# A change to a kernel

A Trainium2 kernel in raw Bass. Each change is traced through the code before it is run; then its result is given, and at the end why.

## The inputs

From the reference program:

~~~python
kernel_name = 'mk_xattn_ffn_d1_seqx_r8_11b690'
~~~

The reference program's inputs, by name, type and shape:

~~~text
x: float32 [64, 128, 128]
ctx_1024: float32 [64, 77, 128]
L0_xattn_Wk: float32 [128, 128]
L0_xattn_Wv: float32 [128, 128]
L0_xattn_bv: float32 [128]
L0_xattn_Wq: float32 [128, 128]
L0_xattn_bq: float32 [128]
L0_xattn_Wo: float32 [128, 128]
L0_xattn_bo: float32 [128]
L0_ffn_w1s: float32 [128, 512]
L0_ffn_w2s: float32 [128, 512]
L0_ffn_w3s: float32 [512, 128]
L0_ffn_W1: float32 [8, 128, 512]
L0_ffn_W2: float32 [8, 128, 512]
L0_ffn_W3: float32 [8, 512, 128]
L0_ffn_Wg: float32 [128, 8]
~~~

## The kernel

This version passes the check below. Parts that the changes do not touch are left out, as marked.

~~~python
from collections import namedtuple
from contextlib import ExitStack
import numpy as np
import concourse.bass as bass
from concourse import mybir
F32 = mybir.dt.float32
F32R = mybir.dt.float32r
BF16 = mybir.dt.bfloat16
I32 = mybir.dt.int32
ALU = mybir.AluOpType
ACT = mybir.ActivationFunctionType
AX = mybir.AxisListType
P = 128
B, K, D = 64, 77, 128
G = 4
NG = B // G
E, F = 8, 512
NK = F // P
TOK = B * P
R = 2 * P
# ... lines 21 to 23 left out
ROW = 2 * D + 1
PAD_TILES = TOK // R + 1
LIST_TILES = E * PAD_TILES + 1
RING = 8
PERIOD = 4
ENTRIES = PERIOD * SINGLES
STAGES = 4
LATE = 4
# ... lines 32 to 36 left out
UP_BANKS = ((0, 4), (2, 3))
T_BANKS = (7, 1)
LAST_BANKS = (1, 5, 6, 7)
NOWHERE = 4 * TOK
QUOTA = (0,) * 2 + (4,) * 10 + (3,) * 4
HALVES = (2,) * 4 + (1,) * 8 + (0,) * 4
Step = namedtuple("Step", "n lap slot")
def step(h, off, ring):
    lap, slot = divmod(off, ring)
    return Step(h * ring + off, h + lap, slot)
def is_single(t):
    return t.slot % PERIOD == PERIOD - 1 or isinstance(t.n, int) and t.n == TILES - 1
def entry(t):
    return ENTRIES - 1 if isinstance(t.n, int) and t.n == TILES - 1 else t.n
def landed(slot, laps):
    return (16 if slot % PERIOD == PERIOD - 1 else 32) * laps
def later_than(s, k):
    return not isinstance(s.n, int) or s.n >= k
def chunks(i):
    first = sum(QUOTA[:i])
    return range(first, first + QUOTA[i])
def halves(i):
    first = sum(HALVES[:i])
# ... lines 60 to 62 left out
def xattn_moe(nc, x, ctx_t, keys_in, values_in, w1s, w2s, w3s, W1, W2, W3, out):
# ... lines 64 to 67 left out
    with ExitStack() as stack:
# ... lines 69 to 72 left out
        bank = [stack.enter_context(nc.psum_tensor(f"bank{i}", [P, 512], F32)) for i in range(6)]
# ... lines 74 to 76 left out
        w3 = sb("w3", [P, (E + 1) * NK * D])
# ... lines 78 to 83 left out
        xh = [sb(f"xh{i}", [P, R], F32R) for i in range(2)]
        xl = [sb(f"xl{i}", [P, R], F32R) for i in range(2)]
# ... lines 86 to 96 left out
        ident = identwg[:, 0:P]
# ... lines 98 to 100 left out
        pad_i = sb("pad_i", [1, E], I32)
# ... lines 102 to 117 left out
        te = sb("te", [1, ENTRIES], I32)
        to = sb("to", [1, ENTRIES], I32)
        with ExitStack() as early:
            def eb(name, shape, dt=F32):
                return early.enter_context(nc.sbuf_tensor(name, shape, dt))
            raw = [eb(f"raw{i}", [P, F]) for i in range(2)]
# ... lines 124 to 158 left out
            stage = [eb(f"stage{i}", [P, G * ROW]) for i in range(STAGES)]
        w12_t = [sb(f"w12_t{i}", [P, 4 * F], F32R) for i in range(2)]
        ws_raw = sg[1][:, 0:2 * F]
# ... lines 162 to 164 left out
        def pair_entries(table):
            return table[:, :].rearrange("p (c s) -> p c s", s=PERIOD)[:, 0:PAIRS // (PERIOD - 1), 0:PERIOD - 1]
        def single_entries(table):
            return table[:, :].rearrange("p (c s) -> p c s", s=PERIOD)[:, :, PERIOD - 1]
        spent = res[:, :, :].rearrange("p b d -> p (b d)")
        w3_t = [spent[:, i * F:(i + 1) * F] for i in range(2)]
        row_in = [spent[:, 2 * F + i * 2 * ROW:2 * F + (i + 1) * 2 * ROW].rearrange("p (j c) -> p j c", j=2)
                  for i in range(RING)]
        y_part = spent[:, 0:LATE * G * D]
        out_at = 2 * F + RING * 2 * ROW
        pair_out = [t[:, i * R:(i + 1) * R] for t in row_buf for i in range(2)]
        single_out = [spent[:, out_at + i * D:out_at + (i + 1) * D] for i in range(RING // PERIOD)]
        row_out = [single_out[i // PERIOD] if i % PERIOD == PERIOD - 1 else pair_out[i - i // PERIOD]
                   for i in range(RING)]
        ge = sge
        gg = [sg[1][:, i * NK * R:(i + 1) * NK * R] for i in range(2)]
# ... lines 181 to 184 left out
        names = """keys_loaded values_loaded wshared_loaded w3_loaded w3s_loaded
# ... lines 186 to 191 left out
        n2_ready n2T_ps hi_ready lo_ready gate_ps up_ps gelu_done inner_ready down_ps acc_ready
        id_staged zero_acc lists_full pads_ready tiles_ready padded
        xT_ps x_hi x_ready s_turn_ps w12_copied w3_copied r_up_ps r_gelu r_inner r_down_ps r_out
        y_read y_based last_down last_out y_stored
        act_passed dve_passed pool_passed""".split()
        S = {n: sem(n) for n in names}
        T = namedtuple("Sems", names)(**S)
# ... lines 199 to 201 left out
        listed = [sem(f"listed{i}") for i in range(STAGES)]
        tile_loaded = [sem(f"tile_loaded{i}") for i in range(RING)]
        scattered = [sem(f"scattered{i}") for i in range(RING)]
# ... lines 205 to 207 left out
            return slice(g * G, (g + 1) * G)
        def pair(g, q):
            return res[:, g * G + 2 * q:g * G + 2 * q + 2, :].rearrange("p b d -> p d b")
        def staged(g):
            return stage[g % STAGES][:, :].rearrange("p (g c) -> p g c", g=G)
        def laps(g, ring):
            return g // ring + 1
        def score_bank(g):
            return bank[1] if g == 1 else bank[4]
        def tile(h, off):
            return step(h, off, RING)
        def t_ahead(t, k):
            lap, slot = divmod(t.slot + k, RING)
# ... lines 221 to 226 stand in the diff
            return SINGLES - 1 if t.slot % PERIOD != PERIOD - 1 else t.lap * (RING // PERIOD) + t.slot // PERIOD
        first = RING + 2
        loops = (TILES - 2 - first) // RING
        def run_routed(eng, slot):
            for s in range(-1, first):
                slot(step(0, s, RING), s)
            with eng.Fori(0, loops) as h:
                for u in range(RING):
                    slot(tile(h, first + u), None)
            for s in range(first + loops * RING, TILES):
                slot(tile(0, s), s)
        def carry(eng, passed):
            eng.sem_inc(passed, 1)
        block = stack.enter_context(nc.Block())
        @block.sync
        def _(sp):
            def load_x(g):
                if g >= 2:
                    sp.wait_ge(T.stats1, g - 1)
                sp.dma_start(res[:, group(g), :], x_v[:, group(g), :]).then_inc(x_loaded[g % 2], 16)
            def load_ctx(g):
                if g >= 2:
                    sp.wait_ge(T.v_ps, g - 1)
                sp.dma_start(cxT[g % 2][:, :], ctx_t[:, g * G * K:(g + 1) * G * K]).then_inc(cx_loaded[g % 2], 16)
            def load_half(n):
                if n >= 2:
                    sp.wait_ge(T.half_split, n - 1)
                src = (W1, W2)[n % 2]
                sp.dma_start(raw[n % 2][:, :], src[n // 2, :, :]).then_inc(raw_loaded[n % 2], 16)
# ... lines 256 to 259 left out
            for dst, src in ((0, w1s), (1, w2s)):
                sp.dma_start(ws_raw[:, dst * F:(dst + 1) * F], src).then_inc(T.wshared_loaded, 16)
            sp.dma_start(w3[:, E * NK * D:].rearrange("p (s d) -> p s d", d=D),
# ... lines 263 to 265 left out
                load_half(n)
            for i in range(NG):
                if i + 2 < NG:
                    if i >= 1:
                        load_x(i + 2)
                    load_ctx(i + 2)
                for n in halves(i):
                    if n >= 2:
                        load_half(n)
            sp.dma_start(w3[:, 0:E * NK * D].rearrange("p (s d) -> p s d", d=D),
                         W3.rearrange("e (k p) d -> p (e k) d", p=P)).then_inc(T.w3_loaded, 16)
            def pad(row):
                sp.dma_start(rows[bass.ds(row, P), :], padding[:, :]).then_inc(T.padded, 16)
# ... lines 279 to 292 stand in the diff
                    sp.dma_start(row_in[t.slot][:, 0, :], rows[bass.ds(row, P), :]).then_inc(tile_loaded[t.slot], 16)
# ... lines 294 to 302 stand in the diff
            for k in range(TILES // RING * RING, TILES):
                load_tile(tile(0, k))
            for r in range(RING):
                sp.wait_ge(scattered[r], landed(r, TILES // RING) + (16 if r == (TILES - 1) % RING else 0))
            cut = (LATE - 1) * G * D
            first, last = slice((NG - LATE) * G, (NG - 1) * G), slice((NG - 1) * G, NG * G)
            sp.dma_start(y_part[:, cut:].rearrange("p (b d) -> p b d", d=D), out_v[:, last, :]).then_inc(T.y_read, 16)
            sp.wait_ge(T.y_read, 16)
            sp.dma_start(y_part[:, 0:cut].rearrange("p (b d) -> p b d", d=D), out_v[:, first, :]).then_inc(T.y_read, 16)
            sp.wait_ge(T.y_based, 2)
            sp.dma_start(out_v[:, first, :], y_part[:, 0:cut].rearrange("p (b d) -> p b d", d=D)
                         ).then_inc(T.y_stored, 16)
            def store(j, n):
                at = cut + j * D
                sp.wait_ge(T.last_out, j + n)
                sp.dma_start(out_v[:, (NG - 1) * G + j:(NG - 1) * G + j + n, :],
# ... lines 319 to 321 left out
            sp.wait_ge(T.y_stored, 4 * 16)
        @block.gpsimd
        def _(pool):
            def const(ins):
                ins.then_inc(T.pool_consts, 1)
            const(nc.gpsimd.memset(ident, 0.0))
# ... lines 328 to 331 left out
            for g in range(G):
                const(nc.gpsimd.iota(start_b[:, g, :], [[PAD_TILES * R // P, E]], base=0, channel_multiplier=0,
# ... lines 334 to 337 left out
            nc.gpsimd.affine_select(out=ident, in_=ident, compare_op=ALU.not_equal, fill=1.0, base=0,
                                    pattern=[[-1, P]], channel_multiplier=1).then_inc(T.consts, 1)
            def rstd1(g):
                pool.wait_ge(T.stats1, g + 1)
                nc.gpsimd.tensor_scalar(ve1[g % 2][:, :], st1[g % 2][:, :, 2], 1.0 / D, EPS, ALU.mult, ALU.add
# ... lines 343 to 347 left out
                nc.gpsimd.tensor_tensor(nt1[g % 2][:, :], st1[g % 2][:, :, 1], rs1[g % 2][:, :], ALU.mult
                                        ).then_inc(T.nt1_ready, 1)
                nc.gpsimd.tensor_tensor(std1[g % 4][:, :], ve1[g % 2][:, :], rs1[g % 2][:, :], ALU.mult
                                        ).then_inc(T.std1_ready, 1)
                pool.wait_ge(T.nt1_ready, g + 1)
                nc.gpsimd.tensor_scalar(nb1[g % 2][:, :], nt1[g % 2][:, :], -1.0, 1.0, ALU.mult, ALU.add
                                        ).then_inc(T.nb1_ready, 1)
            def norm1(g):
# ... lines 356 to 358 left out
                for j in range(G):
                    last = nc.gpsimd.tensor_scalar(b4(xn[g % 2][:, :])[:, j, :], res[:, g * G + j, :],
                                                   rs1[g % 2][:, j:j + 1], nb1[g % 2][:, j:j + 1], ALU.mult, ALU.add)
# ... lines 362 to 373 left out
            const(nc.gpsimd.iota(start_e[:, :], [[PAD_TILES * R, E]], base=0, channel_multiplier=0,
# ... lines 375 to 380 left out
            def split(n):
                base = n // 2 * 4 * F + n % 2 * 2 * F
                hi = w12[:, base:base + F]
                pool.wait_ge(raw_loaded[n % 2], 16 * laps(n, 2))
                nc.gpsimd.tensor_copy(hi, raw[n % 2][:, :]).then_inc(T.half_hi, 1)
                pool.wait_ge(T.half_hi, n + 1)
                nc.gpsimd.tensor_tensor(w12[:, base + F:base + 2 * F], raw[n % 2][:, :], hi.bitcast(F32), ALU.subtract
                                        ).then_inc(T.half_split, 1)
            def rstd2(g):
                pool.wait_ge(T.stats2, g + 1)
                nc.gpsimd.tensor_scalar(ve2[g % 2][:, :], st2[g % 2][:, :, 2], 1.0 / D, EPS, ALU.mult, ALU.add
# ... lines 392 to 395 left out
            def number_rows(g):
                if g >= STAGES:
                    pool.wait_ge(listed[g % STAGES], G * 16 * laps(g - STAGES, STAGES))
# ... lines 399 to 402 left out
            def to_lists(g):
# ... lines 404 to 406 left out
                else:
                    pool.wait_ge(T.acc_ready, g + 1)
                pool.wait_ge(T.pos_ready, g + 1)
                pool.wait_ge(T.n2_ready, g + 1)
                for j in range(G):
                    nc.gpsimd.indirect_dma_start(
                        rows, bass.IndirectOffsetOnAxis(ap=pos[g % 4][:, j:j + 1], axis=0),
                        stage[g % STAGES][:, j * ROW:(j + 1) * ROW], None, bounds_check=E * PAD_TILES * R - 1,
                        oob_is_err=False).then_inc(listed[g % STAGES], 16)
# ... lines 416 to 442 left out
            def slot(t, s):
                if t_has(s, 0):
                    for j in range(1 if is_single(t) else 2):
                        pool.wait_ge(T.r_out, 2 * t.n + j + 1)
                        carry(pool, T.pool_passed)
                        nc.gpsimd.indirect_dma_start(
                            out_rows, bass.IndirectOffsetOnAxis(ap=row_in[t.slot][:, j, 2 * D:ROW].bitcast(I32), axis=0),
                            row_out[t.slot][:, j * D:(j + 1) * D], None, bounds_check=TOK - 1, oob_is_err=False
                        ).then_inc(scattered[t.slot], 16)
            run_routed(pool, slot)
        @block.scalar
        def _(act):
# ... lines 455 to 484 left out
            def gelu(n):
                act.wait_ge(T.gate_ps, n + 1)
                if n >= 2:
                    act.wait_ge(T.inner_ready, n - 1)
                nc.scalar.activation(sge[n % 2][:, :], bank[2][:, :], ACT.Gelu).then_inc(T.gelu_done, 1)
# ... lines 490 to 522 left out
            for i in range(2, NG):
# ... lines 524 to 526 left out
                for n in chunks(i)[0:2]:
                    gelu(n)
                evac_values(i)
                for n in chunks(i)[2:3]:
                    gelu(n)
# ... lines 532 to 535 left out
                for n in chunks(i)[3:]:
                    gelu(n)
            for n in range(NK * (NG - 3), NK * (NG - 2)):
                gelu(n)
            evac_hi(NG - 1)
            for k in range(2):
                gelu(NK * (NG - 2) + k)
            def copy_w12(t, w, e):
                if w == 0 and later_than(t, 2):
                    act.wait_ge(T.r_up_ps, 2 * (t.n - 1))
                    carry(act, T.act_passed)
                nc.scalar.copy(w12_t[t.slot % 2][:, w * 2 * F:(w + 1) * 2 * F],
                               w12[:, bass.ds(e * (4 * F) + w * 2 * F, 2 * F)].bitcast(F32)
                               ).then_inc(T.w12_copied, 1)
            def r_gelu(t, half):
                act.wait_ge(T.r_up_ps, 2 * t.n + half + 1)
                if later_than(t, 1):
                    act.wait_ge(T.r_inner, 2 * t.n - 1 + half)
                nc.scalar.activation(ge[half][:, :], bank[UP_BANKS[half][0]][:, :], ACT.Gelu
                                     ).then_inc(T.r_gelu, 2 if is_single(t) else 1)
# ... lines 556 to 580 stand in the diff
            for k in range(NK):
                gelu(NK * (NG - 1) + k)
            act.wait_ge(T.last_out, 3)
            at = ((LATE - 1) * G + 2) * D
            act.dma_start(out_v[:, (NG - 1) * G + 2, :], y_part[:, at:at + D]).then_inc(T.y_stored, 16)
        @block.vector
        def _(dve):
            def stats1(g):
                dve.wait_ge(x_loaded[g % 2], 16 * laps(g, 2))
                if g >= 2:
                    dve.wait_ge(T.nt1_ready, g - 1)
                for q in range(2):
                    last = nc.vector.bn_stats(st1[g % 2][:, 2 * q:2 * q + 2, :].rearrange("p b c -> p (b c)"), pair(g, q))
                last.then_inc(T.stats1, 1)
            def residual(g):
                dve.wait_ge(T.att_ps, g + 1)
                dve.wait_ge(T.rsum_ready, g + 1)
                for j in range(G):
                    at = j // 2 * 512 + j % 2 * VC
                    last = nc.vector.scalar_tensor_tensor(res[:, g * G + j, :], xy[:, at:at + D], rsm[g % 2][:, j:j + 1],
                                                          res[:, g * G + j, :], ALU.mult, ALU.add)
                last.then_inc(T.res_ready, 1)
            def att_logits(g):
                dve.wait_ge(T.lgx_ready, g + 1)
                sums = pr[:, :].rearrange("p (g c) -> p g c", g=G)[:, :, K:SC]
                nc.vector.tensor_tensor(lgw[:, :, :], lgx[g % 2][:, :, :], sums.to_broadcast([P, G, E]), ALU.mult
# ... lines 607 to 610 left out
                nc.vector.tensor_tensor(lg[:, :, :].rearrange("p (h j) e -> p h j e", h=2),
                                        lgw[:, :, :].rearrange("p (h j) e -> p h j e", h=2), at_x, ALU.add
# ... lines 613 to 624 left out
            def choose(g):
# ... lines 626 to 629 left out
                nc.vector.tensor_tensor(is_best[:, :, :], is_best[:, :, :],
                                        weight[:, :].unsqueeze(1).to_broadcast([P, G, E]), ALU.mult
# ... lines 632 to 640 left out
            def norm2(g):
                dve.wait_ge(T.rstd2, g + 1)
                if g >= STAGES:
                    dve.wait_ge(listed[g % STAGES], G * 16 * laps(g - STAGES, STAGES))
                for j in range(G):
                    last = nc.vector.tensor_scalar(staged(g)[:, j, D:2 * D], res[:, g * G + j, :], st2[g % 2][:, j, 1:2],
                                                   rs2[g % 2][:, j:j + 1], ALU.subtract, ALU.mult)
                last.then_inc(T.n2_ready, 1)
            def maxima(g):
# ... lines 650 to 653 left out
                nc.vector.tensor_tensor(lgx[g % 2][:, :, :], sc[:, :, K:KC],
                                        std1[g % 4][:, :].unsqueeze(2).to_broadcast([P, G, E]), ALU.mult
# ... lines 656 to 660 left out
            def positions(g):
                dve.wait_ge(T.ranks_ps, g + 1)
                nc.vector.tensor_tensor(at_row[:, :, :], bank[5][:, 0:G * E].rearrange("p (g e) -> p g e", g=G),
                                        oh[g % 2][:, :, :], ALU.mult).then_inc(T.ranks_read, 1)
                dve.wait_ge(T.ranks_read, g + 1)
                nc.vector.tensor_reduce(pos_f[:, :], at_row[:, :, :], AX.X, ALU.add).then_inc(T.pos_summed, 1)
                dve.wait_ge(T.pos_summed, g + 1)
                nc.vector.tensor_copy(pos[g % 4][:, :], pos_f[:, :]).then_inc(T.pos_ready, 1)
            def low(g):
                dve.wait_ge(T.hi_ready, g + 1)
                nc.vector.tensor_tensor(slo[g % 2], bank[7], shi[g % 2].bitcast(F32), ALU.subtract
                                        ).then_inc(T.lo_ready, 1)
            def inner(n, slot=None):
                s, k = divmod(n, NK)
                dve.wait_ge(T.gelu_done, n + 1)
                dve.wait_ge(T.up_ps, n + 1)
                if k == 0 and 2 <= s < NG - 1:
                    dve.wait_ge(T.down_ps, s - 1)
                into = sg[s % 2 if slot is None else slot]
                nc.vector.tensor_tensor(into[:, k * 512:(k + 1) * 512], sge[n % 2][:, :], bank[3][:, :], ALU.mult
                                        ).then_inc(T.inner_ready, 1)
            def accumulate(g):
                dve.wait_ge(T.down_ps, g + 1)
                into = res[:, group(g), :] if is_late(g) else staged(g)[:, :, 0:D]
                nc.vector.tensor_tensor(into, res[:, group(g), :], b4(bank[1][:, :]), ALU.add).then_inc(T.acc_ready, 1)
            stats1(0)
            dve.wait_ge(T.fold_k_ps, 1)
            nc.vector.tensor_reduce(qsum[:, :], bank[2][:, 0:P], AX.X, ALU.add).then_inc(T.qsum_ready, 1)
            dve.wait_ge(T.qsum_ready, 1)
            nc.vector.tensor_scalar(qcol[:, :], qsum[:, :], bank[2][:, P:P + 1], -1.0 / D, ALU.subtract, ALU.mult
                                    ).then_inc(T.qcol_ready, 1)
            dve.wait_ge(T.qcol_ready, 1)
            nc.vector.tensor_scalar(fold_k[:, :], bank[2][:, 0:P], qcol[:, :], SCALE, ALU.add, ALU.mult
# ... lines 694 to 704 left out
            for w in range(2):
                base = E * 4 * F + w * 2 * F
                nc.vector.tensor_copy(w12[:, base:base + F], ws_raw[:, w * F:(w + 1) * F]).then_inc(T.wsplit_hi, 1)
            reciprocals(0)
            dve.wait_ge(T.wsplit_hi, 2)
            for w in range(2):
                base = E * 4 * F + w * 2 * F
                nc.vector.tensor_tensor(w12[:, base + F:base + 2 * F], ws_raw[:, w * F:(w + 1) * F],
                                        w12[:, base:base + F].bitcast(F32), ALU.subtract).then_inc(T.wsplit_lo, 1)
# ... lines 714 to 722 left out
            positions(0)
            stats1(3)
            for i in range(2, NG):
                a, d = i - 1, i - 3
                for n in chunks(i)[0:1]:
                    inner(n)
# ... lines 729 to 732 left out
                for n in chunks(i)[1:2]:
                    inner(n)
# ... lines 735 to 737 left out
                for n in chunks(i)[2:3]:
                    inner(n)
                maxima(i)
                norm2(a)
                positions(a)
                reciprocals(i)
                low(a)
                if 0 <= d < NG - LATE:
                    accumulate(d)
                for n in chunks(i)[3:]:
                    inner(n)
            end = NG - 1
            inner(NK * (NG - 3))
            residual(end)
            stats2(end)
            att_logits(end)
# ... lines 754 to 761 stand in the diff
                ins.then_inc(T.choice, 1)
                dve.wait_ge(T.choice, links[0])
            dve.wait_ge(T.counted, NG)
            ranks = bank[5][0:1, 0:E]
            link(nc.vector.tensor_copy(pad_i[:, :], ranks))
            dve.sem_inc(T.pads_ready, 1)
            inner(NK * (NG - 3) + 2)
            link(nc.vector.tensor_tensor(cnt[:, :], ranks, start_e[0:1, :], ALU.subtract))
            link(nc.vector.tensor_scalar(cnt_i[:, :], cnt[:, :], float(P - 1), None, ALU.add))
            link(nc.vector.tensor_single_scalar(half_i[:, :], cnt_i[:, :], int(np.log2(P)), ALU.arith_shift_right))
            link(nc.vector.tensor_single_scalar(pair_i[:, :], cnt_i[:, :], int(np.log2(R)), ALU.arith_shift_right))
            link(nc.vector.tensor_copy(halves_f[:, :], half_i[:, :]))
            link(nc.vector.tensor_copy(pairs_f[:, :], pair_i[:, :]))
            accumulate(NG - 4)
            inner(NK * (NG - 3) + 3)
            low(end)
            first_e = ones_f[0:1, :].to_broadcast([1, E])
            link(nc.vector.tensor_tensor_scan(tend[:, :], first_e, pairs_f[:, :], 0.0, ALU.mult, ALU.add))
            link(nc.vector.tensor_scalar(spare[:, :], pairs_f[:, :], -1.0, float(PAD_TILES), ALU.mult, ALU.add))
            link(nc.vector.tensor_tensor(tcmp, iota_t[:, :].unsqueeze(2).to_broadcast([1, PAIRS, E]),
                                         tend[:, :].unsqueeze(1).to_broadcast([1, PAIRS, E]), ALU.is_ge))
            inner(NK * (NG - 2))
            link(nc.vector.tensor_tensor(tskip, tcmp, spare[:, :].unsqueeze(1).to_broadcast([1, PAIRS, E]), ALU.mult))
            link(nc.vector.tensor_reduce(to_f[:, :], tskip, AX.X, ALU.add))
            link(nc.vector.tensor_tensor(to_f[:, :], to_f[:, :], iota_t[:, :], ALU.add))
            rows_of = to_f[:, :].rearrange("p (c s) -> p c s", s=PERIOD - 1)
            link(nc.vector.tensor_scalar(pair_entries(to), rows_of, float(E * PAD_TILES), float(R), ALU.min, ALU.mult))
            link(nc.vector.tensor_reduce(te_f[:, :], tcmp, AX.X, ALU.add))
# ... lines 790 to 795 stand in the diff
            link(nc.vector.tensor_tensor_scan(left_end[:, :], first_e, left[:, :], 0.0, ALU.mult, ALU.add))
            link(nc.vector.tensor_tensor(left_step[:, :], taken_e[:, 1:E + 1], taken_e[:, 0:E], ALU.subtract))
# ... lines 798 to 804 stand in the diff
            link(nc.vector.tensor_tensor(sskip, scmp, left_step[:, :].unsqueeze(1).to_broadcast([1, SINGLES, E]),
                                         ALU.mult))
            so_f, se_f = to_f[:, 0:SINGLES], te_f[:, 0:SINGLES]
            link(nc.vector.tensor_reduce(so_f, sskip, AX.X, ALU.add))
            link(nc.vector.scalar_tensor_tensor(so_f, taken_e[:, 0:1].to_broadcast([1, SINGLES]), 2.0, so_f, ALU.mult,
                                                ALU.add))
            link(nc.vector.tensor_tensor(so_f, so_f, order, ALU.add))
            link(nc.vector.tensor_scalar(single_entries(to), so_f, float(2 * E * PAD_TILES), float(P), ALU.min, ALU.mult))
# ... lines 813 to 862 stand in the diff
                    s_turned(t)
                for half in range(2):
                    if t_has(s, 1):
                        if not is_single(t_ahead(t, 1)):
                            r_inner(t_ahead(t, 1), half)
                        elif half:
                            s_inner(t_ahead(t, 1))
                    if t_has(s, 0) and not is_single(t):
# ... lines 871 to 879 stand in the diff
            late = (NG - LATE) * G
            flat = res[:, late:NG * G, :].rearrange("p b d -> p (b d)")
            cut = (LATE - 1) * G * D
            dve.wait_ge(T.y_read, 16)
            nc.vector.tensor_tensor(y_part[:, cut:], y_part[:, cut:], flat[:, cut:], ALU.add).then_inc(T.y_based, 1)
            dve.wait_ge(T.y_read, 32)
            nc.vector.tensor_tensor(y_part[:, 0:cut], y_part[:, 0:cut], flat[:, 0:cut], ALU.add).then_inc(T.y_based, 1)
            dve.wait_ge(T.y_based, 2)
            for j in range(G):
                dve.wait_ge(T.last_down, j + 1)
                at = cut + j * D
                nc.vector.tensor_tensor(y_part[:, at:at + D], y_part[:, at:at + D], bank[LAST_BANKS[j]][:, 0:D],
                                        ALU.add).then_inc(T.last_out, 1)
        @block.tensor
        def _(pe):
            mm, tr = nc.tensor.matmul, nc.tensor.transpose
# ... lines 896 to 903 left out
            def transpose_in(g):
# ... lines 905 to 907 left out
                for j in range(G):
                    last = tr(bank[0][:, j * P:(j + 1) * P], b4(xn[g % 2][:, :])[:, j, :], ident)
                last.then_inc(T.xnT_ps, 1)
            def keys(g):
                pe.wait_ge(cx_loaded[g % 2], 16 * laps(g, 2))
# ... lines 913 to 942 left out
            def transpose_probs(g):
                pe.wait_ge(T.exp_done, g + 1)
                pe.wait_ge(T.lgx_ready, g + 1)
                for j in range(G):
                    last = tr(score_bank(g)[0:SC, j * P:(j + 1) * P], pr[:, j * SC:(j + 1) * SC], ident)
# ... lines 948 to 960 left out
            def transpose_n2(g):
# ... lines 962 to 964 left out
                for j in range(G):
                    last = tr(bank[7][:, j * P:(j + 1) * P], staged(g)[:, j, D:2 * D], ident)
                last.then_inc(T.n2T_ps, 1)
            def up(n):
                s, k = divmod(n, NK)
                if n == 0:
                    pe.wait_ge(T.v_sb, 2)
                    pe.wait_ge(T.wsplit_lo, 2)
                    pe.wait_ge(T.w3s_loaded, 16)
                if k == 0:
                    pe.wait_ge(T.lo_ready, s + 1)
                for w, done in ((0, T.gate_ps), (1, T.up_ps)):
                    if n >= 1:
                        pe.wait_ge((T.gelu_done, T.inner_ready)[w], n)
                    base = E * 4 * F + w * 2 * F + k * P
                    hi, lo = w12[:, base:base + P], w12[:, base + F:base + F + P]
                    dst = bank[2 + w][:, :]
                    mm(dst, hi, shi[s % 2], start=True, stop=False)
                    mm(dst, hi, slo[s % 2], start=False, stop=False)
                    mm(dst, lo, shi[s % 2], start=False, stop=True).then_inc(done, 1)
            def down(g, half):
                if half == 0:
                    pe.wait_ge(T.inner_ready, NK * (g + 1))
                    if g >= 1:
                        pe.wait_ge(T.acc_ready, g)
                for j in range(2 * half, 2 * half + 2):
                    for k in range(NK):
                        last = mm(bank[1][:, j * D:(j + 1) * D], sg[g % 2][:, k * 512 + j * P:k * 512 + (j + 1) * P],
                                  w3[:, (E * NK + k) * D:(E * NK + k + 1) * D], start=k == 0, stop=k == NK - 1)
                if half:
                    last.then_inc(T.down_ps, 1)
            def count(first, batches, lhsT, rhs):
                return mm(bank[5][:, first * E:(first + batches) * E], lhsT, rhs,
# ... lines 998 to 1006 left out
            def finish_count(g):
                pe.wait_ge(T.ranks_read, g + 1)
                all_oh = oh[g % 2][:, :, :].rearrange("p g e -> p (g e)")
                last = count(0, G, rest[:, :], all_oh)
                for j in range(1, G):
                    last = count(0, j, ones_b[:, :], oh[g % 2][:, j:j + 1, :].to_broadcast([P, j, E]))
                last.then_inc(T.counted, 1)
# ... lines 1014 to 1038 left out
            finish_count(0)
            transpose_in(2)
            keys(2)
            for i in range(2, NG):
                a, d = i - 1, i - 3
                down_now = 0 <= d < NG - LATE
                for n in chunks(i)[0:1]:
                    up(n)
                attend(a)
                for n in chunks(i)[1:2]:
                    up(n)
                values(i)
                for n in chunks(i)[2:3]:
                    up(n)
                rank(a)
                scores(i)
                for n in chunks(i)[3:]:
                    up(n)
                if down_now:
                    down(d, 0)
                transpose_n2(a)
                transpose_probs(i)
                if down_now:
                    down(d, 1)
                finish_count(a)
                if i + 1 < NG:
                    transpose_in(i + 1)
                    keys(i + 1)
            end = NG - 1
            up(NK * (NG - 3))
            attend(end)
# ... lines 1070 to 1090 stand in the diff
                if half == 0:
                    pe.wait_ge(T.w12_copied, 2 * (t.n + 1))
                if later_than(t, 1):
                    pe.wait_ge(T.r_inner, 2 * t.n - 1 + (half and not after_single(t)))
                for w in range(2):
                    for k in (2 * half, 2 * half + 1):
                        base = w * 2 * F + k * P
                        hi, lo = w12_t[q][:, base:base + P], w12_t[q][:, base + F:base + F + P]
                        dst = bank[UP_BANKS[half][w]][:, k % 2 * R:(k % 2 + 1) * R]
                        mm(dst, hi, xh[q][:, :], start=True, stop=False)
                        mm(dst, hi, xl[q][:, :], start=False, stop=False)
                        last = mm(dst, lo, xh[q][:, :], start=False, stop=True)
                last.then_inc(T.r_up_ps, 1)
            def s_up(t, w):
                q = t.slot % 2
                if w == 0:
                    pe.wait_ge(T.w12_copied, 2 * (t.n + 1))
                    pe.wait_ge(T.r_inner, 2 * t.n - 1)
                base = w * 2 * F
                hi, lo = w12_t[q][:, base:base + F], w12_t[q][:, base + F:base + 2 * F]
                dst = bank[UP_BANKS[0][w]][:, :]
                mm(dst, xh[q][:, 0:P], hi, start=True, stop=False)
                mm(dst, xh[q][:, 0:P], lo, start=False, stop=False)
                mm(dst, xl[q][:, 0:P], hi, start=False, stop=True).then_inc(T.r_up_ps, 1)
            def s_turn(t):
                pe.wait_ge(T.r_inner, 2 * t.n + 1)
                pe.wait_ge(T.r_out, 2 * t.n)
                for k in range(NK):
                    last = tr(bank[6][:, k * P:(k + 1) * P], gg[t.slot % 2][:, F + k * P:F + (k + 1) * P], ident)
                last.then_inc(T.s_turn_ps, 1)
            def r_down(t, j):
                wide = P if is_single(t) else R
                if j == 0:
                    pe.wait_ge(T.r_inner, 2 * (t.n + 1))
                    pe.wait_ge(T.w3_copied, t.n + 1)
                if later_than(t, 1):
                    pe.wait_ge(T.r_out, 2 * t.n - 1 + j)
                for k in range(NK):
                    last = mm(bank[5 + j][:, 0:D], gg[t.slot % 2][:, k * wide + j * P:k * wide + (j + 1) * P],
                              w3_t[t.slot % 2][:, k * D:(k + 1) * D], start=k == 0, stop=k == NK - 1)
# ... lines 1131 to 1142 stand in the diff
                    pe.wait_ge(T.x_ready, t.n + 2)
                for half in range(2):
                    if t_has(s, 1):
                        (s_up if is_single(t_ahead(t, 1)) else r_up)(t_ahead(t, 1), half)
                    if t_has(s, 0):
                        if not is_single(t):
                            r_down(t, half)
                        elif half:
# ... lines 1151 to 1160 stand in the diff
            pe.wait_ge(T.inner_ready, NK * NG - 1)
            pe.wait_ge(T.r_out, 2 * TILES)
            for j in range(G):
                for k in range(NK - 1):
                    mm(bank[LAST_BANKS[j]][:, 0:D], sg[0][:, k * 512 + j * P:k * 512 + (j + 1) * P],
                       w3[:, (E * NK + k) * D:(E * NK + k + 1) * D], start=k == 0, stop=False)
            pe.wait_ge(T.inner_ready, NK * NG)
            k = NK - 1
            for j in range(G):
                mm(bank[LAST_BANKS[j]][:, 0:D], sg[0][:, k * 512 + j * P:k * 512 + (j + 1) * P],
                   w3[:, (E * NK + k) * D:(E * NK + k + 1) * D], start=False, stop=True).then_inc(T.last_down, 1)
_INS = ['x', 'ctx_t', 'keys_in', 'values_in', 'L0_ffn_w1s', 'L0_ffn_w2s', 'L0_ffn_w3s', 'L0_ffn_W1', 'L0_ffn_W2', 'L0_ffn_W3']
def kernel(**inputs):
# ... lines 1174 to 1194 left out
~~~

## The check

Each version is built for the chip and then run in the instruction-level simulator with its race detector on. The run must end, and the outputs must be finite and agree with the reference within bounds. A version can fail by a data race, a semaphore race, a deadlock, NaN or inf, wrong values, a read of memory that it has not written, or a refusal by the build. The simulator fills memory that was never written with NaN and refuses most reads of bytes that still belong to an earlier tile. The race detector takes semaphore waits and drains, with what follows from them, as order. Queue order serves between TensorE's matmuls and transposes, except in the row-tile case below; on another engine it does not order a compute instruction's write after an earlier compute instruction's read, whatever the distance. It also counts as data races, when nothing orders them, two engines on one PSUM bank and 32-partition quadrant, reads included; two matmuls from different row tiles of one tiling mode into one bank and quadrant; and two Pool instructions in which different Q7 cores both read or both write the same 16 partitions, the cores being counted from each operand's start partition. A wait on an engine's compute instruction covers its earlier compute instructions. Most reads of SBUF or PSUM bytes last written under another tensor's name are refused, padding included.

## Change 1, to the kernel above

~~~diff
--- before.py
+++ after.py
@@ -221,6 +221,10 @@
             return Step(t.n + k, t.lap + lap, slot)
         def t_has(s, k):
             return s is None or 0 <= s + k < TILES
+        def turned(t):
+            if isinstance(t.n, int) and t.n == 1:
+                return bank[6]
+            return bank[T_BANKS[t.slot % 2]]
         def after_single(t):
             return t.slot % PERIOD == 0
         def single_no(t):
@@ -279,14 +283,14 @@
             for j in range(2):
                 pad(E * PAD_TILES * R + j * P)
             sp.wait_ge(T.pads_ready, 1)
-            for e in range(E):
-                pad(sp.value_load(pad_i[0:1, e:e + 1], min_val=0, max_val=(LIST_TILES - 1) * R))
-            def load_tile(t, first=False):
-                row = sp.value_load(to[0:1, bass.ds(entry(t), 1)], min_val=0, max_val=(LIST_TILES - 1) * R)
-                if first:
-                    sp.wait_ge(T.padded, (E + 2) * 16)
-                    for r in range(STAGES):
-                        sp.wait_ge(listed[r], G * 16 * (NG // STAGES))
+            def rows_at(table):
+                return nc.values_load_multi_w_load_instructions(table, engines=[mybir.EngineType.SP], min_val=0,
+                                                                max_val=(LIST_TILES - 1) * R)[1]
+            for row in rows_at(pad_i[0:1, :]):
+                pad(row)
+            def load_tile(t, row=None):
+                if row is None:
+                    row = sp.value_load(to[0:1, bass.ds(entry(t), 1)], min_val=0, max_val=(LIST_TILES - 1) * R)
                 if later_than(t, RING):
                     sp.wait_ge(scattered[t.slot], landed(t.slot, t.lap))
                 if is_single(t):
@@ -294,9 +298,16 @@
                 else:
                     sp.dma_start(row_in[t.slot], rows[bass.ds(row, R), :].rearrange("(j p) c -> p j c", j=2)
                                  ).then_inc(tile_loaded[t.slot], 16)
+            sp.wait_ge(T.tiles_ready, 1)
+            pairs_first = rows_at(to[0:1, 0:PERIOD - 1])
+            sp.wait_ge(T.padded, (E + 2) * 16)
+            for r in range(STAGES):
+                sp.wait_ge(listed[r], G * 16 * (NG // STAGES))
+            for k in range(PERIOD - 1):
+                load_tile(tile(0, k), pairs_first[k])
             sp.wait_ge(T.tiles_ready, 2)
-            for k in range(RING):
-                load_tile(tile(0, k), first=k == 0)
+            for k in range(PERIOD - 1, RING):
+                load_tile(tile(0, k))
             with sp.Fori(1, TILES // RING) as h:
                 for u in range(RING):
                     load_tile(tile(h, u))
@@ -556,25 +567,30 @@
             def load_expert(t):
                 return act.value_load(te[0:1, bass.ds(entry(t), 1)], min_val=0, max_val=E - 1)
             def slot(t, s):
-                if t_has(s, 2):
+                if t_has(s, 2) and s != -1:
+                    if s == 1:
+                        act.wait_ge(T.tiles_ready, 2)
                     f = t_ahead(t, 2)
                     e = load_expert(f)
                 for half in range(2):
-                    if t_has(s, 2):
+                    if t_has(s, 2) and s != -1:
                         copy_w12(f, half, e)
                     if t_has(s, 1) and not (half and is_single(t_ahead(t, 1))):
                         r_gelu(t_ahead(t, 1), half)
-            act.wait_ge(T.tiles_ready, 2)
+            act.wait_ge(T.tiles_ready, 1)
             act.wait_ge(T.half_split, NG)
             act.wait_ge(T.att_ps, NG)
             act.wait_ge(T.xy_read, NG)
             e = load_expert(tile(0, 0))
-            for w in range(2):
-                copy_w12(tile(0, 0), w, e)
-            for k in range(2, NK):
-                gelu(NK * (NG - 2) + k)
+            copy_w12(tile(0, 0), 0, e)
+            gelu(NK * (NG - 2) + 2)
+            copy_w12(tile(0, 0), 1, e)
+            gelu(NK * (NG - 2) + 3)
             for r in range(STAGES):
                 act.wait_ge(listed[r], G * 16 * (NG // STAGES))
+            e = load_expert(tile(0, 1))
+            for w in range(2):
+                copy_w12(tile(0, 1), w, e)
             act.wait_ge(T.inner_ready, NK * (NG - 1))
             run_routed(act, slot)
             act.wait_ge(T.r_inner, 2 * TILES)
@@ -754,8 +770,47 @@
             choose_best(end)
             choose(end)
             inner(NK * (NG - 3) + 1)
+            dve.wait_ge(listed[end % STAGES], G * 16 * laps(end - STAGES, STAGES))
+            positions(end)
             norm2(end)
-            positions(end)
+            def copy_w3(t):
+                e = dve.value_load(te[0:1, bass.ds(entry(t), 1)], min_val=0, max_val=E - 1)
+                if later_than(t, 2):
+                    dve.wait_ge(T.r_down_ps, 2 * (t.n - 1))
+                    carry(dve, T.dve_passed)
+                nc.vector.tensor_copy(w3_t[t.slot % 2], w3[:, bass.ds(e * F, F)]).then_inc(T.w3_copied, 1)
+            def r_inner(t, half):
+                dve.wait_ge(T.r_gelu, 2 * t.n + half + 1)
+                if half == 0 and later_than(t, 2):
+                    dve.wait_ge(T.r_down_ps, 2 * (t.n - 1))
+                nc.vector.tensor_tensor(gg[t.slot % 2][:, half * F:(half + 1) * F], ge[half][:, :],
+                                        bank[UP_BANKS[half][1]][:, :], ALU.mult).then_inc(T.r_inner, 1)
+            def s_inner(t):
+                dve.wait_ge(T.r_gelu, 2 * t.n + 2)
+                dve.wait_ge(T.r_up_ps, 2 * t.n + 2)
+                if later_than(t, 2):
+                    dve.wait_ge(T.r_down_ps, 2 * (t.n - 1))
+                nc.vector.tensor_tensor(gg[t.slot % 2][:, F:2 * F], ge[0][:, :], bank[UP_BANKS[0][1]][:, :], ALU.mult
+                                        ).then_inc(T.r_inner, 1)
+            def s_turned(t):
+                dve.wait_ge(T.s_turn_ps, single_no(t) + 1)
+                nc.vector.tensor_copy(gg[t.slot % 2][:, 0:F], bank[6][:, :]).then_inc(T.r_inner, 1)
+            def r_out(t, j):
+                dve.wait_ge(T.r_down_ps, 2 * t.n + j + 1)
+                if j == 0 and later_than(t, RING):
+                    dve.wait_ge(scattered[t.slot], landed(t.slot, t.lap))
+                nc.vector.tensor_tensor(row_out[t.slot][:, j * D:(j + 1) * D], row_in[t.slot][:, j, 0:D],
+                                        bank[5 + j][:, 0:D], ALU.add).then_inc(T.r_out, 2 if is_single(t) else 1)
+            def parts(t):
+                n = P if is_single(t) else R
+                dve.wait_ge(T.xT_ps, t.n + 1)
+                if later_than(t, 2):
+                    dve.wait_ge(T.r_up_ps, 2 * (t.n - 1))
+                src = turned(t)[:, 0:n]
+                nc.vector.tensor_copy(xh[t.slot % 2][:, 0:n], src).then_inc(T.x_hi, 1)
+                dve.wait_ge(T.x_hi, t.n + 1)
+                nc.vector.tensor_tensor(xl[t.slot % 2][:, 0:n], src, xh[t.slot % 2][:, 0:n].bitcast(F32), ALU.subtract
+                                        ).then_inc(T.x_ready, 1)
             links = [4 * NG]
             def link(ins):
                 links[0] += 1
@@ -790,6 +845,7 @@
             experts_of = te_f[:, :].rearrange("p (c s) -> p c s", s=PERIOD - 1)
             link(nc.vector.tensor_scalar(pair_entries(te), experts_of, float(E - 1), None, ALU.min))
             dve.sem_inc(T.tiles_ready, 1)
+            inner(NK * (NG - 2) + 1)
             link(nc.vector.tensor_scalar(taken[:, 1:E + 1], tend[:, :], float(PAIRS), None, ALU.min))
             link(nc.vector.tensor_tensor(taken_e[:, 0:E], taken[:, 1:E + 1], taken[:, 0:E], ALU.subtract))
             link(nc.vector.scalar_tensor_tensor(left[:, :], taken_e[:, 0:E], -2.0, halves_f[:, :], ALU.mult, ALU.add))
@@ -798,7 +854,11 @@
             link(nc.vector.scalar_tensor_tensor(left_step[:, :], left_step[:, :], 2.0, left[:, :], ALU.mult,
                                                 ALU.subtract))
             link(nc.vector.tensor_scalar(left_step[:, :], left_step[:, :], float(2 * PAD_TILES), None, ALU.add))
-            inner(NK * (NG - 2) + 1)
+            inner(NK * (NG - 2) + 2)
+            accumulate(NG - 3)
+            inner(NK * (NG - 2) + 3)
+            dve.wait_ge(T.w3_loaded, 16)
+            parts(tile(0, 0))
             order = iota_t[:, 0:SINGLES]
             link(nc.vector.tensor_tensor(scmp, order.unsqueeze(2).to_broadcast([1, SINGLES, E]),
                                          left_end[:, :].unsqueeze(1).to_broadcast([1, SINGLES, E]), ALU.is_ge))
@@ -813,50 +873,11 @@
             link(nc.vector.tensor_reduce(se_f, scmp, AX.X, ALU.add))
             link(nc.vector.tensor_scalar(single_entries(te), se_f, float(E - 1), None, ALU.min))
             dve.sem_inc(T.tiles_ready, 1)
-            accumulate(NG - 3)
-            inner(NK * (NG - 2) + 2)
-            inner(NK * (NG - 2) + 3)
-            def copy_w3(t):
-                e = dve.value_load(te[0:1, bass.ds(entry(t), 1)], min_val=0, max_val=E - 1)
-                if later_than(t, 2):
-                    dve.wait_ge(T.r_down_ps, 2 * (t.n - 1))
-                    carry(dve, T.dve_passed)
-                nc.vector.tensor_copy(w3_t[t.slot % 2], w3[:, bass.ds(e * F, F)]).then_inc(T.w3_copied, 1)
-            def r_inner(t, half):
-                dve.wait_ge(T.r_gelu, 2 * t.n + half + 1)
-                if half == 0 and later_than(t, 2):
-                    dve.wait_ge(T.r_down_ps, 2 * (t.n - 1))
-                nc.vector.tensor_tensor(gg[t.slot % 2][:, half * F:(half + 1) * F], ge[half][:, :],
-                                        bank[UP_BANKS[half][1]][:, :], ALU.mult).then_inc(T.r_inner, 1)
-            def s_inner(t):
-                dve.wait_ge(T.r_gelu, 2 * t.n + 2)
-                dve.wait_ge(T.r_up_ps, 2 * t.n + 2)
-                if later_than(t, 2):
-                    dve.wait_ge(T.r_down_ps, 2 * (t.n - 1))
-                nc.vector.tensor_tensor(gg[t.slot % 2][:, F:2 * F], ge[0][:, :], bank[UP_BANKS[0][1]][:, :], ALU.mult
-                                        ).then_inc(T.r_inner, 1)
-            def s_turned(t):
-                dve.wait_ge(T.s_turn_ps, single_no(t) + 1)
-                nc.vector.tensor_copy(gg[t.slot % 2][:, 0:F], bank[6][:, :]).then_inc(T.r_inner, 1)
-            def r_out(t, j):
-                dve.wait_ge(T.r_down_ps, 2 * t.n + j + 1)
-                if j == 0 and later_than(t, RING):
-                    dve.wait_ge(scattered[t.slot], landed(t.slot, t.lap))
-                nc.vector.tensor_tensor(row_out[t.slot][:, j * D:(j + 1) * D], row_in[t.slot][:, j, 0:D],
-                                        bank[5 + j][:, 0:D], ALU.add).then_inc(T.r_out, 2 if is_single(t) else 1)
-            def parts(t):
-                n = P if is_single(t) else R
-                dve.wait_ge(T.xT_ps, t.n + 1)
-                if later_than(t, 2):
-                    dve.wait_ge(T.r_up_ps, 2 * (t.n - 1))
-                src = bank[T_BANKS[t.slot % 2]][:, 0:n]
-                nc.vector.tensor_copy(xh[t.slot % 2][:, 0:n], src).then_inc(T.x_hi, 1)
-                dve.wait_ge(T.x_hi, t.n + 1)
-                nc.vector.tensor_tensor(xl[t.slot % 2][:, 0:n], src, xh[t.slot % 2][:, 0:n].bitcast(F32), ALU.subtract
-                                        ).then_inc(T.x_ready, 1)
             def slot(t, s):
                 if t_has(s, 2):
                     parts(t_ahead(t, 2))
+                if s == -1:
+                    accumulate(NG - 2)
                 if t_has(s, 1):
                     copy_w3(t_ahead(t, 1))
                 if t_has(s, 0) and is_single(t):
@@ -871,9 +892,6 @@
                         r_out(t, half)
                 if t_has(s, 0) and is_single(t):
                     r_out(t, 0)
-            dve.wait_ge(T.w3_loaded, 16)
-            parts(tile(0, 0))
-            accumulate(NG - 2)
             run_routed(dve, slot)
             for k in range(NK):
                 inner(NK * end + k, slot=0)
@@ -1070,21 +1088,21 @@
             down(NG - 4, 0)
             up(NK * (NG - 3) + 1)
             rank(end)
+            up(NK * (NG - 3) + 2)
+            finish_count(end)
             down(NG - 4, 1)
-            finish_count(end)
-            up(NK * (NG - 3) + 2)
             up(NK * (NG - 3) + 3)
             transpose_n2(end)
             up(NK * (NG - 2))
             down(NG - 3, 0)
             up(NK * (NG - 2) + 1)
+            up(NK * (NG - 2) + 2)
             down(NG - 3, 1)
-            up(NK * (NG - 2) + 2)
             up(NK * (NG - 2) + 3)
             def fetch_T(t):
                 pe.wait_ge(tile_loaded[t.slot], 16 * (t.lap + 1))
                 for j in range(1 if is_single(t) else 2):
-                    last = tr(bank[T_BANKS[t.slot % 2]][:, j * P:(j + 1) * P], row_in[t.slot][:, j, D:2 * D], ident)
+                    last = tr(turned(t)[:, j * P:(j + 1) * P], row_in[t.slot][:, j, D:2 * D], ident)
                 last.then_inc(T.xT_ps, 1)
             def r_up(t, half):
                 q = t.slot % 2
@@ -1131,12 +1149,15 @@
                 last.then_inc(T.r_down_ps, 2 if is_single(t) else 1)
             def slot(t, s):
                 if s == -1:
+                    down(NG - 2, 0)
+                    fetch_T(t_ahead(t, 2))
                     pe.wait_ge(T.x_ready, 1)
                     r_up(t_ahead(t, 1), 0)
-                    pe.wait_ge(T.acc_ready, NG - 1)
-                    fetch_T(t_ahead(t, 2))
+                    down(NG - 2, 1)
                     r_up(t_ahead(t, 1), 1)
                     return
+                if s == 1:
+                    pe.wait_ge(T.acc_ready, NG - 1)
                 if t_has(s, 2):
                     fetch_T(t_ahead(t, 2))
                 if t_has(s, 1):
@@ -1151,10 +1172,8 @@
                             r_down(t, 0)
                         else:
                             s_turn(t)
-            down(NG - 2, 0)
             pe.wait_ge(T.lo_ready, NG)
             fetch_T(tile(0, 0))
-            down(NG - 2, 1)
             run_routed(pe, slot)
             for k in range(NK):
                 up(NK * end + k)
~~~

### Trace

1. Hunks in order.
- `turned(t)`: tile 1 uses `bank[6]`, other tiles `T_BANKS` (7, 1).
- SP: `rows_at` loads `pad_i` and `to[0:1, 0:3]` in groups. Tiles 0 to 2 load after `tiles_ready` 1, tiles 3 to 7 after 2.
- ACT: tile 0's weights are copied after `tiles_ready` 1, interleaved with gelu 58 and 59. Tile 1's are copied before `run_routed`, and slot -1 copies none. Slot 1 waits for `tiles_ready` 2.
- DVE: `positions(end)` comes before `norm2(end)` with a new `listed` wait. Helpers move up. inner 57, 58, 59, `accumulate(13)` and `parts(tile 0)` move ahead of parts of the singles chain. `accumulate(14)` moves into slot -1.
- PE: `finish_count(end)` and up 54 and 58 move. `down(14)` is split inside slot -1. The wait for `acc_ready` 15 moves to slot 1.

2. Tables. Could SP or ACT read an entry not yet written? `tiles_ready` becomes 1 after `link(... pair_entries(te) ...)`, and `link` waits for `choice`. Pair entries are indices 0, 1, 2, 4, and so on. SP reads 0 to 2; ACT reads `te` at 0 and 1, and at 2 in slot 0. The later DVE writes go to `single_entries`, 3, 7, 11, so the bytes are disjoint. ACT needs entry 3 in slot 1, where `if s == 1: act.wait_ge(T.tiles_ready, 2)` stands before `load_expert`. SP reads entry 3 after its own wait for 2. DVE reads `te` only after its whole chain. This closes.

3. Early row loads. `row_in` starts at column 1024 of `res`; the first three slots take 3*514 columns, ending at 2566, within groups 2 to 5. SP first waits `padded` at 160 and every `listed[r]` at 256. For these groups `to_lists` waited for `acc_ready` and `n2_ready`, so accumulate and norm2 have read them. The same waits cover `rows` in DRAM. The grouped load gives eight values for `pad_i` and three for `to`, matching both loops.

4. `positions(end)` writes `pos[15 % 4] = pos[3]`, last read by the list DMAs of group 11. The new wait is 64*laps(11, 4) = 192, the count after groups 3, 7 and 11. Can group 15 supply it? Its `to_lists` needs `pos_ready` 16, so no. Can the wait stick? Group 11 needs `acc_ready` 12, and `accumulate(11)` ran at i = 14. It closes.

5. The counts on PE and DVE. PE: up 53, rank 15, up 54 (needs `inner_ready` 54, given by inner 53), `finish_count(15)` (needs `ranks_read` 16 from positions), `down(12, 1)`, up 55, `transpose_n2(15)`. DVE: inner 53, positions, norm2, wait `counted` 16, inner 54, `accumulate(12)` (`down_ps` 13), inner 55, low 15. Of DVE's steps, each PE step needs only earlier ones. `finish_count` writes bank 5 after the ranks are read; the two halves of `down(12)` write bank 1, so the up in between disturbs neither.

6. Next stretch. PE: up 56, `down(13, 0)`, up 57, up 58 (needs `inner_ready` 58), `down(13, 1)`, up 59. DVE: inner 56, pair chain, `tiles_ready` 1, inner 57, links, inner 58, `accumulate(13)`, inner 59. ACT: gelu 56 and 57, wait `tiles_ready` 1, copy, gelu 58, copy, gelu 59. inner 57 needs gelu 57, issued before ACT's wait. inner 58 needs gelu 58, which follows `tiles_ready` 1, already given. `accumulate(13)` needs `down_ps` 14, behind up 58, which needs inner 57 only. Up 59 needs inner 58 and gelu 58. No cycle. Before inner 56 overwrites `sg[0]`, `down_ps` 13 is waited for.

7. Start of routing. PE waits `lo_ready` 16, then `fetch_T(0)` needs `tile_loaded[0]` 16, which SP gives without `tiles_ready` 2. DVE's `parts(tile 0)` waits `xT_ps` 1, while the singles chain still stands behind it. Would SP need that chain for tile 0 or 1? `pairs_first` is loaded after `tiles_ready` 1, so no. In slot -1 PE runs `down(14, 0)` (`inner_ready` 60, `acc_ready` 14), `fetch_T(1)`, `r_up(0, 0)`, `down(14, 1)`, `r_up(0, 1)`. DVE runs `parts(1)`, `accumulate(14)` (`down_ps` 15), `copy_w3(0)`, `r_inner(0, ·)`. PE's `r_up` needs `w12_copied` 2, given by ACT before its `listed` waits. No cycle.

8. Bank 6. Step (0, -1) has slot 7, lap -1; two ahead is n = 1, slot 1, lap 0, so `turned` gives bank 6 to PE and DVE alike; in the `Fori`, n is not an int. If `xy` covers bank 6 (lines left out), its last readers are `residual(15)` and `att_logits(15)`, before `low(15)` on DVE, and PE waited for `lo_ready` 16. The next writer is `r_down(0, 1)` in slot 0, after `pe.wait_ge(T.x_ready, t.n + 2)` = 2, signalled by the second read in `parts(1)`. A reader and a writer never meet.

9. Bank 1. `down(14)` writes it after `acc_ready` 14. `accumulate(14)` reads it, and the next writer is `fetch_T(3)` in slot 1, behind `pe.wait_ge(T.acc_ready, NG - 1)` = 15. Tile 2 uses bank 7, read by `parts(0)`; its fetch in slot 0 follows the `x_ready` 1 wait of slot -1. `r_up(0, 1)` enters banks 2 and 3 after `inner_ready` 60, which covers gelu 59 and inner 59.

10. `w12_t[1]` is now written before ACT's wait for `inner_ready` 60, and `w12_t[0]` before `tiles_ready` 2. Both lie over the `early` tensors. Could PE still read `stage` or DVE a scratch tensor there? gelu 59 waited `gate_ps` 60, behind `transpose_n2(15)` on PE; the `listed` waits cover Pool's DMAs; for `w12_t[0]`, `tiles_ready` 1 follows `low(15)`, whose `hi_ready` 16 follows that transpose. DVE's norm2, positions and choose precede `tiles_ready` 1. The singles chain scratch (`scmp`, `sskip`, `left_end`, `taken`) is declared in left-out lines. If any of it lay under `w12_t`, the copies would race with it; the printed lines do not show that.

11. `w12_copied` counts: 2 after tile 0, 4 after tile 1. `r_up(1, 0)` in slot 0 waits for 4. Tile 2's copy waits `r_up_ps` 2, so `w12_t[0]` has been read. Slot -1 on ACT does only `r_gelu(0, ·)`, after `inner_ready` 60, so `ge = sge` is free. `gg[0]` lies in `sg[1]`, last read by `down(13)`, which precedes the first `r_up_ps` on PE.

12. Could the early `parts(0)` overwrite live data? `xh[0]` and `xl[0]` are declared outside `early`, and no earlier printed code uses them. `accumulate(13)` and `accumulate(14)` write `res` groups 13 and 14, columns 6656 up, beyond the routed area ending at 5392.

13. Weighing: every printed count and bank change closes. The riskiest new access is PE's `fetch_T(1)` into bank 6 with `r_down(0, 1)` behind it, closed by the wait for `x_ready` 2. What remains is unseen scratch placement under `w12_t`, where a failure would be a data race. The forecast is a pass.

Verdict before the run: it passes the check (chance of passing: 77 in 100).

### Result

The version passed the check.

## Why change 1 passed

A near version failed with a data race:

~~~text
RaceCondition: Single-core race (core 0)
WRITE(pos3) without proper synchronization with prior op READ(pos3) that updates listed3 to 144, but this WRITE only waited on listed3 >= 128.
Prior Instruction I-1204 :  PL DMACopy out=[dt.float32@token_rows_set:[[257, 67840], [1, 257]]] in=[dt.float32@stage3_set:[[1028, 128], [1, 257]], dt.int32@pos3_set:[[4, 128], [1, 1]], R[Pool_val_67583_1202]] queue=qPoolDynamic mode=Copy oob_is_err=False cce_op=AluOpType.bypass single_packet=False ant_dge_precooked=False  update:S[listed3]+=16
[cut]
~~~

From that version to this one:

~~~diff
--- before.py
+++ after.py
@@ -771,4 +771,5 @@
             choose(end)
             inner(NK * (NG - 3) + 1)
+            dve.wait_ge(listed[end % STAGES], G * 16 * laps(end - STAGES, STAGES))
             positions(end)
             norm2(end)
~~~

The easiest place to break is `pos[3]`. `positions(g)` writes `pos[g % 4]`, and the list DMAs read it as offsets. The change puts `positions(end)`, group 15, ahead of `norm2(end)`. Before the change, the wait inside `norm2(end)`, `listed[3]` at 64 * 3 = 192, stood between those DMAs and the write. The line that keeps the order is `dve.wait_ge(listed[end % STAGES], G * 16 * laps(end - STAGES, STAGES))`, now ahead of `positions(end)`. At 192, the four DMAs of each of groups 3, 7 and 11 have completed. Group 15 cannot supply any of that count, since its DMAs need `pos_ready` 16.

The near version differs only in lacking this line. Its message names the pair: a WRITE of pos3 against the READ by I-1204, which takes `listed3` to 144. That is the first DMA of group 11, since groups 3 and 7 end at 128. The write had waited only for 128, the value `norm2(11)` waits for.

The rule comes from the message and the checker's description: DVE's write needs order from semaphore waits and drains, with what follows from them, that covers the DMA's earlier read. The Trainium skill's DMA page agrees that completion is known only from the full semaphore count.

On a chip. No chip run of this version is shown, and a pass in the simulator leaves that open.

The trace in hindsight. The forecast was right. Step 4 decided it: the count of 192, its supply by groups 3, 7 and 11, and the exclusion of group 15 all recount correctly, and the near version's message confirms that hazard. Step 13 named bank 6 as the riskiest access instead; its closing by `x_ready` 2 also holds.

Step 6 is false in "which needs inner 57 only": `up(58)` also waits for `gelu_done` 58, given by gelu 57. That gelu precedes ACT's wait for `tiles_ready`, so the absence of a cycle stands.

Step 10 rested on left-out declarations for scratch under `w12_t`, and step 8 on the unseen extent of `xy`. The pass shows that the simulator found no race in either place; it does not show the placement.

To carry over. When two helper calls on one engine swap places, list the waits inside the one that used to come first and check whether the other relied on them. For a ring buffer read by DMAs, recompute the semaphore count that covers the last reader of that slot.
